# A change to a kernel

A Trainium2 kernel in raw Bass. Each change is traced through the code before it is run; then its result is given, and at the end why.

## The inputs

From the reference program:

~~~python
kernel_name = 'mk_conv_preact_d2_conv_nhwc768_r4_5d087d'
~~~

The reference program's inputs, by name, type and shape:

~~~text
x: float32 [16, 32, 32, 192]
L0_conv_w_qkv: float32 [576, 192]
L0_conv_b_qkv: float32 [576]
L0_conv_w_proj: float32 [192, 192]
L0_conv_b_proj: float32 [192]
L0_conv_rel_pos_h: float32 [63, 16]
L0_conv_rel_pos_w: float32 [63, 16]
L1_conv_registers: float32 [16, 192]
L1_conv_qkv_w: float32 [576, 192]
L1_conv_qkv_b: float32 [576]
L1_conv_out_w: float32 [192, 192]
L1_conv_out_b: float32 [192]
~~~

## The kernel

This version passes the check below. Parts that the changes do not touch are left out, as marked.

~~~python
import concourse.bass as bass
from concourse import mybir
from contextlib import ExitStack
B, H, W, C = 16, 32, 32, 192
S = H * W
NH, D = 12, 16
G, GH = 3, 4
TT = S // 128
CH = C // 2
REG = 16
KW = S + 32
WIN = 7
EPS = 1e-5
BIG = 60000.0
ROWS_MAX = (96, 112)
ROWS = 113
GC = GH * D
CG = C // 32
RELS = 4
QD, VAR, SLOTS = S // 4, 4, 3
PHASES = (2 * G, G)
UNITS = (2 * G * TT, G * (TT + 1))
STEPS = (UNITS[0] * 2, G * (2 + TT * GH))
ITEMS = (GH * 4 * 2, GH * TT)
HALF_UNITS = (6, 9)
SCORES, JOBS = (4, 3), 3
JOB_BANKS = ((4, 5, 7), (3, 4, 5))
TAIL = 3
RING = 2
def is_image(image, n):
    return isinstance(image, int) and image == n
def start_row(q):
    return min(max(q - WIN // 2, 0), H - WIN)
def key_rows(qt):
    return start_row(4 * qt), start_row(4 * qt + 3) + WIN
def query_rows(kt):
    seen = [q for q in range(H) if start_row(q) <= 4 * kt + 3 and start_row(q) + WIN > 4 * kt]
    return seen[0], seen[-1] + 1
def max_jobs(layer, image, part):
    return [("max", layer, image, part, n) for n in range(ITEMS[layer] + 1)]
def rel_jobs(image, g):
    return [("rel", 0, image, g, n) for n in range(RELS)]
def stat_jobs(layer, image):
    return [("stat", layer, image, 0, n) for n in range(2)]
MOVES = ("fill", "ask")
def fill(image, phase):
    return "fill", 0, image, phase, 0
def ask(image, phase):
    return "ask", 0, image, phase, 0
def cost(job):
    return {"rel": 4, "stat": 1, "max": (7, 5)[job[1]]}[job[0]]
def evenly(jobs, first, end):
    total, at, placed = sum(cost(job) for job in jobs), 0, []
    for job in jobs:
        placed.append((first + at * (end - first) // total, job))
        at += cost(job)
    return placed
def plan(steps, placed):
    after, jobs = [[] for _ in range(steps)], []
    for place, job in sorted(placed, key=lambda p: p[0]):
        if job[0] in MOVES:
            after[place].append((0, job, None))
            continue
        before = jobs[len(jobs) - JOBS] if len(jobs) >= JOBS else None
        after[place].append((len(jobs), job, before))
        jobs.append(job)
    return after
def in_turn(*jobs):
    return plan(len(jobs), list(enumerate(jobs)))
def last_job(after):
    jobs = [job for entries in after for _, job, _ in entries if job[0] not in MOVES]
    return jobs[-1] if jobs else None
def plan_l0(image, i1, n0):
    half = ITEMS[0] // 2
    placed = evenly(max_jobs(0, image, 2)[half:], 0, 10)
    placed += evenly(max_jobs(0, image, 3), 23, 41) + evenly(max_jobs(0, image, 4), 41, 59)
    placed += evenly(max_jobs(0, image, 5), 59, 76)
    placed += [(12 + n, job) for n, job in enumerate(rel_jobs(image, 2))]
    placed += [(16 * p - 33, ask(image, p)) for p in (3, 4, 5)] + [(16 * p - 32, fill(image, p)) for p in (3, 4, 5)]
    if i1 is not None:
        placed += evenly(max_jobs(1, i1, 0), 10, 23) + evenly(max_jobs(1, i1, 1), 77, 94)
    if n0 is not None:
        placed += [(40 + 10 * n, job) for n, job in enumerate(stat_jobs(0, n0))]
    return plan(STEPS[0], placed)
def plan_l1(image, i0, n0):
    last = [(65 + 5 * n, job) for n, job in enumerate(stat_jobs(1, i0) if i0 is not None else [])]
    if n0 is None:
        return plan(STEPS[1], evenly(max_jobs(1, image, 2), 5, 60) + last)
    placed = evenly(max_jobs(1, image, 2), 0, 25)
    placed += [(8 + n, job) for n, job in enumerate(rel_jobs(n0, 0))]
    placed += [(17 + n, job) for n, job in enumerate(rel_jobs(n0, 1))]
    placed += [(4, ask(n0, 0)), (5, ask(n0, 1)), (14, ask(n0, 2))]
    placed += [(11, fill(n0, 0)), (11, fill(n0, 1)), (20, fill(n0, 2))]
    placed += evenly(early_maxes(n0), 25, STEPS[1] - TAIL)
    return plan(STEPS[1], placed + last)
def early_maxes(image):
    return max_jobs(0, image, 0) + max_jobs(0, image, 1) + max_jobs(0, image, 2)[:ITEMS[0] // 2]
def first_phases(image, *more):
    return in_turn(*[ask(image, p) for p in range(SLOTS)], *rel_jobs(image, 0), fill(image, 0), fill(image, 1),
                   *rel_jobs(image, 1), fill(image, 2), *early_maxes(image), *more)
def block_stages(i0, i1, n0):
    if i1 is not None:
        yield "prep", 1, i1, []
    if i0 is not None:
        if n0 is not None:
            yield "stats", 0, n0, []
        yield "main", 0, i0, plan_l0(i0, i1, n0)
        yield "out", 0, i0, []
    else:
        yield "jobs", 1, i1, in_turn(*max_jobs(1, i1, 0), *max_jobs(1, i1, 1))
    if n0 is not None:
        yield "prep", 0, n0, []
    if i0 is not None:
        yield "stats", 1, i0, []
    if i1 is not None:
        yield "main", 1, i1, plan_l1(i1, i0, n0)
        yield "out", 1, i1, []
    else:
        yield "jobs", 0, n0, first_phases(n0, *stat_jobs(1, i0))
def before_loop():
    yield "stats", 0, 0, []
    yield "jobs", 0, 0, in_turn(*stat_jobs(0, 0))
    yield "prep", 0, 0, []
    yield "jobs", 0, 0, first_phases(0)
    yield from block_stages(0, None, 1)
def after_loop():
    yield from block_stages(B - 1, B - 2, None)
    yield from block_stages(None, B - 1, None)
def attention_kernel(nc, x, wqkv0, bqkv0, wo0, bo0, relh, relw, regs, wqkv1, bqkv1, wo1, bo1, out):
    F32, F16 = mybir.dt.float32, mybir.dt.float16
    ALU, ACT, AX = mybir.AluOpType, mybir.ActivationFunctionType, mybir.AxisListType
    WQKV, BQKV, WO, BO = (wqkv0, wqkv1), (bqkv0, bqkv1), (wo0, wo1), (bo0, bo1)
# ... lines 133 to 135 left out
    with ctx:
        def sb(name, shape, dt=F32):
            return ctx.enter_context(nc.sbuf_tensor(name, shape, dt))
        def sem(name):
            return ctx.enter_context(nc.semaphore(name))
        def sems(name):
            return [sem(f"{name}_l0"), sem(f"{name}_l1")]
        AR = sb("AR", [128, SLOTS, VAR, 2, GH, QD], F16)
        K0 = sb("K0", [128, NH, S], F16)
        A1, K1 = sb("A1", [128, NH, S], F16), sb("K1", [128, NH, KW], F16)
        queries = nc.dram_tensor("queries", (G, 2, D, 4, GH, QD), F16).ap()
        biases = nc.dram_tensor("biases", (G, 2, 32, 2, 4, GH, QD), F16).ap()
        mid = nc.dram_tensor("mid", (B, 128, TT, C), F32).ap()
        V = [sb(f"V{n}", [128, TT, NH, D + 1]) for n in range(2)]
# ... lines 150 to 152 left out
        xin = sb("xin", [128, TT, C])
        xres = sb("xres", [128, TT, C])
        xn = sb("xn", [128, 2, S])
        oraw = sb("oraw", [128, G, S])
        flat = oraw[:].rearrange("p g n -> p (g n)")
        HI = flat[:, 0:G * S // 2].bitcast(F16).rearrange("p (g n) -> p g n", g=G)
        LO = flat[:, G * S // 2:G * S].bitcast(F16).rearrange("p (g n) -> p g n", g=G)
        WT = [sb(f"WT{n}", [CH + 1, 2, 3 * C]) for n in range(2)]
        WOT = [sb(f"WOT{n}", [CH + 1, 2, C]) for n in range(2)]
        ident = sb("ident", [128, 128])
        gmat = sb("gmat", [CH, CH])
        Z = sb("Z", [128, 2, 2, 48, 4], F16)
        QA = sb("QA", [128, 2, GH, QD], F16)
# ... lines 166 to 175 left out
        negone = sb("negone", [CH, 2])
        mx = sb("mx", [128, ITEMS[0] // 2, 2])
        mxc = [sb("mxc0", [128, ITEMS[0] // 2]), sb("mxc1", [128, ITEMS[1]])]
        mrow = [sb("mrow0", [ITEMS[0] // 2, SLOTS, 128], F16), sb("mrow1", [ITEMS[1], G, 128], F16)]
        rcp = sb("rcp", [128, 2, 4, NH])
        wnat = flat[0:GC, 0:9 * C].rearrange("p (m c) -> p m c", m=9)
# ... lines 182 to 192 left out
        P = ctx.enter_context(nc.psum_tensor("P", [128, 8, 512], F32))
        def banks(a, n, rows=128):
            return P[0:rows, a:a + n, :].rearrange("p b n -> p (b n)")
# ... lines 196 to 198 left out
        stat_used = sems("stat_used")
        nb_done = sems("nb_done")
        xT_done = sems("xT_done")
        xn_act, xn_dve = sems("xn_act"), sems("xn_dve")
        qk_done = sems("qk_done")
        hi_done, lo_done = sems("hi_done"), sems("lo_done")
        v_done = sems("v_done")
        vc_done = sems("vc_done")
        q_in = [sem(f"q_in_set{k}") for k in range(2)]
        k_in = [[sem(f"k_in_l{m}_set{k}") for k in range(2)] for m in range(2)]
        rel_done, relhi_done, rello_done = sem("rel_done"), sem("relhi_done"), sem("rello_done")
        queries_out = [sem(f"queries_out_set{k}") for k in range(2)]
        biases_out = [sem(f"biases_out{g}") for g in range(G)]
        qa_in = [sem(f"qa_in{g}") for g in range(G)]
        ar_in = [sem(f"ar_in{p}") for p in range(PHASES[0])]
        ones_done, ones_again = sems("ones_done"), sem("ones_again")
        mid_out, mid_in = sem("mid_out"), sem("mid_in")
        smax_done = sems("smax_done")
        smax_used = sems("smax_used")
        comb_done = sem("comb_done")
        mrow_in = [[sem(f"mrow_in{p}_l{n}") for p in range(PHASES[n])] for n in range(2)]
# ... lines 220 to 224 left out
        rcp_done = sems("rcp_done")
        on_done = sems("on_done")
        ob_done = sems("ob_done")
        obc_done = sems("obc_done")
        y_done = sems("y_done")
        res_done = sems("res_done")
        out_in = sem("out_in")
        PER_ITEMS = [PHASES[n] * (ITEMS[n] + 1) for n in range(2)]
        PER_Q, PER_K, PER_QA, PER_AR = 12 * 16, 12 * 16, 4 * 16, 6 * 16
        PER_QUERIES, PER_BIASES = (8 * 16, 16 * 16), 4 * 16
        PER_MROW = (VAR * 16, 16)
        SUM_STEPS, POOL_STEPS = 3 * TT - 2, 3 * TT - 2 + 5
        ROWS_IN = (8 + NH - 1 + 12) * 16
        w_in = sems("w_in")
        tab_in = sem("tab_in")
        scratch_zero = sem("scratch_zero")
        consts_done = sem("consts_done")
        rows_done = sem("rows_done")
        rows_in = sem("rows_in")
# ... lines 244 to 255 left out
        def qk_cols(t, k):
            return t[:, 0:2 * C].rearrange("p (g k c) -> p g k c", g=G, k=2)[:, :, k, :]
        def run_stages(eng, stage):
            for s in before_loop():
                stage(*s)
            with eng.Fori(1, B - 1) as i:
                for s in block_stages(i, i - 1, i + 1):
                    stage(*s)
            for s in after_loop():
                stage(*s)
        def consumed(job):
            kind, layer, image, part, n = job
            if kind == "rel":
                return rello_done, (image * G + part) * RELS + n + 1
            if kind == "stat":
                return stat_used[layer], image * 2 + n + 1
            return smax_used[layer], image * PER_ITEMS[layer] + part * (ITEMS[layer] + 1) + n + 1
        def rel_view(bank, n, operand):
            table, part = n // 2, 8 * (n % 2)
            t = operand[:, table, :, :].rearrange("p h (l w) -> p h l w", w=16)
            if table == 0:
                return bank.rearrange("p (l h w) -> p h l w", l=8, h=GH), t[:, :, part:part + 8, :]
            return bank.rearrange("p (w h l) -> p h l w", w=8, h=GH), t[:, :, :, part:part + 8]
        def rows_to_operands(queue, L, im, part, copies, done, take_wait=None):
            def wait(ready, groups):
                queue.wait_ge(ready[L], im * G + groups)
                if take_wait:
                    take_wait((hi_done, lo_done).index(ready) + (0 if groups == 1 else 2))
            for k, (lo, hi) in enumerate(((0, 1), (1, G))):
                for n, (dst, r, src) in enumerate(copies):
                    if n == 0:
                        wait(hi_done, hi)
                    elif src is LO and copies[n - 1][2] is HI:
                        wait(lo_done, hi)
                    for j in range(GH):
                        row = part * GC + D * j
                        queue.dma_start(dst[r:r + D, GH * lo + j:GH * hi:GH, 0:S],
                                        src[row:row + D, lo:hi, :]).then_inc(done[k], 16)
        def blocked(t):
            return t.rearrange("p (v l w) -> p l v w", v=2, w=16)
        def as_image(t):
            return t.rearrange("p (l v w) -> p l v w", v=2, w=16)
        @block.sync
        def _(sp):
            sp.dma_start(xin[:], x_t[0]).then_inc(xin_in, 16)
            for n in range(2):
                if n:
# ... lines 303 to 311 left out
                if n == 0:
                    for k, t in enumerate((relh, relw)):
                        for copy in range(8):
                            sp.dma_start(rtab[:, k, copy * D:(copy + 1) * D], t).then_inc(tab_in, 16)
# ... lines 316 to 318 left out
            def static_rows():
# ... lines 320 to 326 left out
                    sp.dma_start(A1[r:r + 32, :, :],
                                 mask[:, n:n + 1, :].broadcast_to((32, NH, S))).then_inc(rows_in, 16)
                for h in range(NH):
                    sp.dma_start(K1[112:113, h, :], ones).then_inc(rows_in if h < NH - 1 else out_in, 16)
                sp.wait_ge(regkv_done, 1)
                for r, src in ((0, rhi), (16, rlo), (32, rhi)):
                    for j in range(GH):
                        sp.dma_start(K1[r:r + D, j:NH:GH, S:KW], src[D * j:D * j + D, :, :]).then_inc(rows_in, 16)
            def query_blocks(im, g):
                sp.wait_ge(queries_out[min(g, 1)], (im + 1) * PER_QUERIES[min(g, 1)])
                for a in range(4):
                    sp.dma_start(QA[32 * a:32 * a + 32, g % 2, :, :],
                                 queries[g, :, :, a, :, :].rearrange("s d h n -> (s d) h n")).then_inc(qa_in[g], 16)
            def biases_away(im, g):
                for s, (t, ready) in enumerate(((relhi, relhi_done), (rello, rello_done))):
                    sp.wait_ge(ready, (im * G + g + 1) * RELS)
                    for table in range(2):
                        sp.dma_start(biases[g, table, :, s].rearrange("k a h n -> k a (h n)"),
                                     t[:, table, :, :]).then_inc(biases_out[g], 16)
            def fill_slot(im, p):
                g, half = p // 2, p % 2
                if p >= SLOTS:
                    sp.wait_ge(st_done[0], im * STEPS[0] + (p - SLOTS + 1) * STEPS[0] // PHASES[0])
                else:
                    sp.wait_ge(biases_out[g], (im + 1) * PER_BIASES)
                for table in range(2):
                    for b in range(2):
                        rows_ = biases[g, table, D * b:D * b + D, :, 2 * half:2 * half + 2, :, :]
                        rows_ = rows_.rearrange("k s a h n -> (k s) (a h n)")
                        same = slice(2 * b, 2 * b + 2) if table == 0 else slice(b, VAR, 2)
                        sp.dma_start(AR[32 * table:32 * table + 32, p % SLOTS, same, :, :, :],
                                     rows_.unsqueeze(1).broadcast_to((32, 2, 2 * GH * QD))).then_inc(ar_in[p], 16)
            def operands_out(im):
                for k, (lo, hi) in enumerate(((0, 1), (1, G))):
                    if k:
                        query_blocks(im, 0)
                    for s, (t, ready) in enumerate(((HI, hi_done), (LO, lo_done))):
                        sp.wait_ge(ready[0], im * G + hi)
                        for g in range(lo, hi):
                            for j in range(GH):
                                sp.dma_start(queries[g, s, :, :, j, :],
                                             t[D * j:D * j + D, g, :].rearrange("d (a n) -> d a n", a=4)
                                             ).then_inc(queries_out[k], 16)
            def moves(job):
                what, layer, image, part, n = job
                if what == "fill":
                    fill_slot(image, part)
                    if part == 2:
                        query_blocks(image, 2)
                if what == "rel" and n == RELS - 1:
                    biases_away(image, part)
                if what == "max" and n == ITEMS[layer]:
                    sp.wait_ge(*consumed(job))
                    if layer == 0:
                        for v in range(VAR):
                            sp.dma_start(AR[96:97, part % SLOTS, v, :, :, :],
                                         mrow[0][:, part % SLOTS, :]).then_inc(mrow_in[0][part], 16)
                    else:
                        sp.dma_start(A1[ROWS_MAX[1]:ROWS_MAX[1] + 1, GH * part:GH * part + GH, :],
                                     mrow[1][:, part, :]).then_inc(mrow_in[1][part], 16)
            def stage(kind, L, im, after):
                if kind == "prep":
                    if L == 0:
                        filled = im * PER_AR
                        for p in range(0 if is_image(im, 0) else PHASES[0]):
                            sp.wait_ge(ar_in[p], filled)
                        operands_out(im)
                        query_blocks(im, 1)
                    else:
                        rows_to_operands(sp, L, im, 0, ((A1, 0, HI), (A1, 16, HI), (A1, 32, LO)), q_in)
                    if L == 0 and is_image(im, 0):
                        static_rows()
                if kind == "main" and L == 0 and not is_image(im, B - 1):
                    if not is_image(im, 0):
                        sp.wait_ge(out_in, im * 16)
                    sp.dma_start(xin[:], x_t[im + 1]).then_inc(xin_in, 16)
                if kind == "main" and L == 1:
                    seen = min(im + 3, B) if isinstance(im, int) else im + 3
                    moved, stored = seen * 4, im * 16 + 16
                    sp.wait_ge(xT_done[0], moved)
                    sp.wait_ge(nb_done[0], seen)
                    sp.wait_ge(out_in, stored)
                    sp.wait_ge(mid_out, stored)
                    sp.dma_start(xin[:], mid[im]).then_inc(mid_in, 16)
                for step, entries in enumerate(after):
                    if kind == "main" and L == 0 and step == STEPS[0] // G:
                        if is_image(im, 0):
                            sp.wait_ge(rows_in, ROWS_IN)
                            sp.wait_ge(out_in, 16)
                        else:
                            moved, stored = im * 4, im * 16
                            sp.wait_ge(xT_done[1], moved)
                            sp.wait_ge(nb_done[1], im)
                            sp.wait_ge(mid_out, stored)
                        sp.dma_start(xres[:], x_t[im]).then_inc(xres_in, 16)
                    for _, job, _ in entries:
                        moves(job)
                if kind == "out" and L == 0:
                    sp.wait_ge(res_done[0], im * 4 + 4)
                    sp.dma_start(mid[im], xres[:]).then_inc(mid_out, 16)
                if kind == "out" and L == 1:
                    sp.wait_ge(res_done[1], im * 4 + 4)
                    sp.dma_start(out_t[im], xin[:]).then_inc(out_in, 16)
            run_stages(sp, stage)
            sp.wait_ge(out_in, 16 * B + 16)
        @block.gpsimd
        def _(pool):
            step = [0]
            def chained(ins):
                step[0] += 1
                ins.then_inc(pool_chain, 1)
                pool.wait_ge(pool_chain, step[0])
# ... lines 439 to 441 left out
            chained(nc.gpsimd.memset(ident[:], 0.0))
            chained(nc.gpsimd.affine_select(out=ident[:], in_=ident[:], compare_op=ALU.not_equal, fill=1.0,
                                            base=0, pattern=[[-1, 128]], channel_multiplier=1))
            chained(nc.gpsimd.memset(flip, 0.0))
            chained(nc.gpsimd.affine_select(out=flip, in_=flip, compare_op=ALU.not_equal, fill=1.0,
                                            base=-62, pattern=[[1, 63]], channel_multiplier=1))
            chained(nc.gpsimd.memset(gmat[:], 1.0 / (CG * S)))
            gv = gmat[:].rearrange("p (a b) -> p a b", b=CG)
            chained(nc.gpsimd.affine_select(out=gv, in_=gv, compare_op=ALU.is_ge, fill=0.0, base=0,
                                            pattern=[[-CG, CH // CG], [0, CG]], channel_multiplier=1))
            chained(nc.gpsimd.affine_select(out=gv, in_=gv, compare_op=ALU.is_ge, fill=0.0, base=CG - 1,
                                            pattern=[[CG, CH // CG], [0, CG]], channel_multiplier=-1))
            nc.gpsimd.memset(onecol[:], 1.0)
# ... lines 455 to 459 left out
            def static_rows():
# ... lines 461 to 468 left out
                R = WIN // 2
                for n in range(2):
                    chained(nc.gpsimd.memset(mask[:, n, :], 0.0))
                    m = mask[:, n, :].rearrange("p (a b) -> p a b", b=W)
                    def select(lo, hi, base, step_q, cm):
                        sub = m[:, lo:hi, :] if n == 0 else m[:, :, lo:hi]
                        pat = [[step_q, hi - lo], [0, W]] if n == 0 else [[0, H], [step_q, hi - lo]]
                        chained(nc.gpsimd.affine_select(out=sub, in_=sub, compare_op=ALU.is_ge, fill=-BIG,
                                                        base=base, pattern=pat, channel_multiplier=cm))
# ... lines 478 to 483 left out
            def take_wait(n=4):
                nc.gpsimd.tensor_tensor(scratch[:, n:n + 1], negone[:, 0:1], negone[:, 1:2], ALU.mult)
            def statistics(L, im):
                tt, step = nc.gpsimd.tensor_tensor, [0]
                def counted(ins):
                    step[0] += 1
                    ins.then_inc(pool_steps[L], 1)
                def wait_steps():
                    pool.wait_ge(pool_steps[L], im * POOL_STEPS + step[0])
# ... lines 493 to 517 left out
                wait_steps()
                tt(nrm[:, 3, :], nrm[:, 3, :], negone[:], ALU.mult).then_inc(nb_done[L], 1)
                assert step[0] == POOL_STEPS
            def stage(kind, L, im, after):
                if kind == "stats":
                    statistics(L, im)
                    if L == 0 and is_image(im, 0):
                        static_rows()
                if kind == "prep":
                    copies = (((K0, 64, HI), (K0, 80, HI), (K0, 97, LO)), ((K1, 0, HI), (K1, 32, HI), (K1, 16, LO)))
                    rows_to_operands(pool, L, im, 1, copies[L], k_in[L], take_wait)
                again = kind == "jobs" and any(job[0] == "rel" for e in after for _, job, _ in e)
                if again or kind == "out" and (L == 0 or not (isinstance(im, int) and im + 2 >= B)):
                    g, image = (1, im) if again else (2, im) if L == 0 else (1, im + 2)
                    pool.wait_ge(biases_out[g], (image + 1) * PER_BIASES)
                    take_wait()
                    done, count = (ones_again, im + 1) if again else (ones_done[L], im + 1)
                    nc.gpsimd.memset(xn[CH:CH + 1, 1, :], 1.0).then_inc(done, 1)
                    pool.wait_ge(done, count)
            run_stages(pool, stage)
        @block.scalar
        def _(act):
            def copy(out_, in_, scale=1.0):
                return nc.scalar.activation(out_, in_, ACT.Copy, scale=scale)
            for n in range(2):
                act.wait_ge(w_in[n], 16 * 6)
                kb = qk_cols(WT[n][CH:CH + 1, 1, :], 1)
                copy(kb, kb, D ** -0.5).then_inc(kb_done, 1)
                for t in range(24):
                    m, c = t // 2, t % 2
                    act.wait_ge(tr_done, 24 * n + t + 1)
                    if m < 6:
                        dst = qk_cols(WT[n][0:CH, c, :], m // G)[:, m % G, :]
                    elif m < 9:
                        dst = WT[n][0:CH, c, m * GC:(m + 1) * GC]
                    else:
                        dst = WOT[n][0:CH, c, (m - 9) * GC:(m - 8) * GC]
                    copy(dst, P[0:CH, t % 4, 0:GC], D ** -0.5 if m // G == 1 else 1.0).then_inc(wt_done, 1)
            prepared = []
            def rows_moved():
                while prepared:
                    pl, pi = prepared.pop()
                    for k in range(2):
                        if pl == 0:
                            act.wait_ge(queries_out[k], (pi + 1) * PER_QUERIES[k])
                        else:
                            act.wait_ge(q_in[k], (pi + 1) * PER_Q)
                        act.wait_ge(k_in[pl][k], (pi + 1) * PER_K)
            def stage(kind, L, im, after):
                if kind == "prep":
                    act.wait_ge(nb_done[L], im + 1)
                    for half in range(2):
                        act.wait_ge(xT_done[L], im * 4 + 2 * half + 1)
                        dst, src = xn[0:CH, 0, 512 * half:512 * half + 512], P[0:CH, half, :]
                        if L == 0:
                            dst, src = blocked(dst), as_image(src)
                        nc.scalar.activation(dst, src, ACT.Identity, bias=nrm[:, 3, 0:1],
                                             scale=nrm[:, 2, 0:1]).then_inc(xn_act[L], 1)
                    for m, b in enumerate((6, 4, 0)):
                        act.wait_ge(qk_done[L], im * G + m + 1)
                        copy(HI[:, m, :], banks(b, 2)).then_inc(hi_done[L], 1)
                    for n, b in enumerate((2, 3, 6, 7)):
                        act.wait_ge(v_done[L], im * 4 + n + 1)
                        copy(V[L][:, 2 * n:2 * n + 2, :, 0:D],
                             P[:, b, 0:2 * C].rearrange("p (t h d) -> p t h d", t=2, h=NH)).then_inc(vc_done[L], 1)
                    prepared.append((L, im))
                if kind == "jobs":
                    for entries in after:
                        high_parts(entries, L)
                    rows_moved()
                if kind == "main" and L == 0:
                    for step in range(STEPS[0]):
                        u, j = step // 2, 2 * (step % 2)
                        if j == 0 and u >= RING:
                            act.wait_ge(pv_done[0], im * UNITS[0] + u - RING + 1)
                        act.wait_ge(st_done[0], im * STEPS[0] + step + 1)
                        b = 2 * (step % 2)
                        nc.scalar.activation(probs[:, u % RING, j:j + 2, :], P[:, b:b + 2, :],
                                             ACT.Exp).then_inc(p_done[0], 1)
                        high_parts(after[step], L)
                        if j and u and u % TT == 0:
                            phase_out(im, u // TT - 1)
                    phase_out(im, PHASES[0] - 1)
                if kind == "main" and L == 1:
                    step = 0
                    for g in range(G):
                        for u in range(TT + 1):
                            full = g * (TT + 1) + u
                            if full >= RING:
                                act.wait_ge(pv_done[1], im * UNITS[1] + full - RING + 1)
                            for j in range(GH if u else 2):
                                act.wait_ge(st_done[1], im * STEPS[1] + step + 1)
                                n = W * (query_rows(u - 1)[1] - query_rows(u - 1)[0]) if u else 512
                                nc.scalar.activation(probs[:, full % RING, j, 0:n], P[:, step % SCORES[1], 0:n],
                                                     ACT.Exp).then_inc(p_done[1], 1)
                                high_parts(after[step], L)
                                step += 1
                            if u == HALF_UNITS[0] + 1:
                                local_out(im, g, 0)
                            if u == 0 and g:
                                local_out(im, g - 1, 1)
                    local_out(im, G - 1, 1)
                if kind == "out":
                    for half in range(2):
                        act.wait_ge(ob_done[L], im * 2 + half + 1)
                        copy(xn[0:CH, :, half * 512:(half + 1) * 512],
                             P[0:CH, 2 * half:2 * half + 2, :]).then_inc(obc_done[L], 1)
            def high_parts(entries, L):
                for at, job, _ in entries:
                    if job[0] == "ask":
                        ask_queries(job[2], job[3])
                    if job[0] == "rel":
                        act.wait_ge(rel_done, consumed(job)[1])
                        src, dst = rel_view(P[:, JOB_BANKS[L][at % JOBS], :], job[4], relhi)
                        copy(dst, src).then_inc(relhi_done, 1)
            def ask_queries(im, p):
                g, half = p // 2, p % 2
                act.wait_ge(queries_out[min(g, 1)], (im + 1) * PER_QUERIES[min(g, 1)])
                src = queries[g, :, :, 2 * half:2 * half + 2, :, :].rearrange("s d a h n -> (s d) (a h n)")
                for r, rows_ in ((64, 2 * D), (97, D)):
                    act.dma_start(AR[r:r + rows_, p % SLOTS, :, :, :, :],
                                  src[0:rows_, :].unsqueeze(1).broadcast_to((rows_, VAR, 2 * GH * QD))
                                  ).then_inc(ar_in[p], 16)
            def phase_out(im, p):
                half = p % 2
                rows_moved()
                act.wait_ge(pv_done[0], im * UNITS[0] + TT * (p + 1))
                copy(as_image(oraw[:, p // 2, half * 512:(half + 1) * 512]),
                     blocked(P[:, 6, :])).then_inc(o_done[0], 1)
            def local_out(im, g, half):
                rows_moved()
                act.wait_ge(pv_done[1], im * UNITS[1] + g * (TT + 1) + HALF_UNITS[half])
                copy(oraw[:, g, half * 512:(half + 1) * 512], P[:, 6 + half, :]).then_inc(o_done[1], 1)
            run_stages(act, stage)
        @block.vector
        def _(dve):
            V_ = nc.vector
# ... lines 655 to 715 left out
            def stage(kind, L, im, after):
                if kind == "prep":
                    dve.wait_ge(nb_done[L], im + 1)
                    for half in range(2):
                        dve.wait_ge(xT_done[L], im * 4 + 2 * half + 2)
                        dst, src = xn[0:CH, 1, 512 * half:512 * half + 512], P[0:CH, 2 + half, :]
                        if L == 0:
                            dst, src = blocked(dst), as_image(src)
                        V_.tensor_scalar(dst, src, nrm[:, 2, 1:2], nrm[:, 3, 1:2],
                                         ALU.mult, ALU.add).then_inc(xn_dve[L], 1)
                    for m, b in enumerate((6, 4, 0)):
                        dve.wait_ge(hi_done[L], im * G + m + 1)
                        V_.tensor_tensor(LO[:, m, :], banks(b, 2), HI[:, m, :],
                                         ALU.subtract).then_inc(lo_done[L], 1)
                for entries in after:
                    low_parts(entries, L)
                if kind == "out":
                    dve.wait_ge(pv_done[L], im * UNITS[L] + UNITS[L])
                    for q in range(2):
                        dve.wait_ge(ot_done[L], im * TT + 4 * q + 4)
                        src = P[:, 4 * q:4 * q + 4, 0:NH * 32].rearrange("p t (h r) -> p t h r", r=32)
                        V_.reciprocal(rcp[:, q, :, :], src[:, :, :, D]).then_inc(rcp_done[L], 1)
                        dve.wait_ge(rcp_done[L], im * 2 + q + 1)
                        V_.tensor_tensor(onorm[:, 4 * q:4 * q + 4, :].rearrange("p t (h d) -> p t h d", h=NH),
                                         src[:, :, :, 0:D],
                                         rcp[:, q, :, :].unsqueeze(3).broadcast_to((128, 4, NH, D)),
                                         ALU.mult).then_inc(on_done[L], 1)
                    acc = xres if L == 0 else xin
                    if L == 0:
                        dve.wait_ge(xres_in, im * 16 + 16)
                    else:
                        dve.wait_ge(mid_in, im * 16 + 16)
                    for b in range(4):
                        dve.wait_ge(y_done[L], im * 4 + b + 1)
                        y = P[:, 4 + b, 0:2 * C].rearrange("p (t c) -> p t c", t=2)
                        V_.tensor_tensor(acc[:, 2 * b:2 * b + 2, :], y, acc[:, 2 * b:2 * b + 2, :],
                                         ALU.add).then_inc(res_done[L], 1)
            run_stages(dve, stage)
        @block.tensor
        def _(pe):
            mm = nc.tensor.matmul
            def chunks(out_, lhs, rhs):
                mm(out_, lhs(CH, 0), rhs(CH, 0), start=True, stop=False)
                return mm(out_, lhs(CH + 1, 1), rhs(CH + 1, 1), start=False, stop=True)
# ... lines 760 to 784 left out
            def project(L, im):
# ... lines 786 to 790 left out
                for half in range(2):
                    for c in range(2):
                        for t in range(4):
                            last = nc.tensor.transpose(P[0:CH, 2 * c + half, 128 * t:128 * t + 128],
                                                       src[:, 4 * half + t, c * CH:(c + 1) * CH], ident[:])
                        last.then_inc(xT_done[L], 1)
                y_read()
                if L == 1 and not is_image(im, 0):
# ... lines 799 to 817 left out
            def y_read():
                while unread_y:
                    yl, yi = unread_y.pop()
                    pe.wait_ge(res_done[yl], yi * 4 + 4)
            def banks_read(k):
                for ql, qi in unread_qkv:
                    if k == 0:
                        pe.wait_ge(lo_done[ql], qi * G + G)
                    else:
                        pe.wait_ge(vc_done[ql], qi * 4 + 2 * k)
                if k == 2:
                    unread_qkv.clear()
            def run_job(bank, job, before):
# ... lines 831 to 846 left out
                if what == "rel":
                    if n == 0:
                        pe.wait_ge(qa_in[part], (image + 1) * PER_QA)
                        if part:
                            pe.wait_ge(biases_out[part - 1], (image + 1) * PER_BIASES)
                    q = QA[:, part % 2, :, :].rearrange("p h (l w) -> p h l w", w=16)
                    table = n // 2
# ... lines 854 to 861 left out
                if n == 0 and layer == 0:
                    if part in (0, 2):
                        pe.wait_ge(k_in[0][part // 2], (image + 1) * PER_K)
                    if is_image(image, 0):
                        pe.wait_ge(rows_in, ROWS_IN)
                        pe.wait_ge(out_in, 16)
                    pe.wait_ge(ar_in[part], (image + 1) * PER_AR)
                if n == 0 and layer == 1 and part < 2:
# ... lines 870 to 893 left out
            def run_jobs(entries, L):
                for at, job, before in entries:
                    if job[0] not in MOVES:
                        banks_read(2)
                        run_job(P[:, JOB_BANKS[L][at % JOBS], :], job, before)
            def jobs_read(after):
                job = last_job(after)
                if job:
                    pe.wait_ge(*consumed(job))
            def attend_global(im, after):
                y_read()
                def use(u):
                    p, kt = u // TT, u % TT
                    pe.wait_ge(p_done[0], im * STEPS[0] + 2 * u + 2)
                    if u == 0:
                        banks_read(2)
                    elif kt == 0:
                        pe.wait_ge(o_done[0], im * PHASES[0] + p)
                    for j in range(GH):
                        last = mm(P[32 * j:32 * j + D + 1, 6, :], V[0][:, kt, GH * (p // 2) + j, :],
                                  probs[:, u % RING, j, :], start=(kt == 0), stop=(kt == TT - 1))
                    last.then_inc(pv_done[0], 1)
                for u in range(UNITS[0]):
# ... lines 917 to 919 left out
                    if u == 2 * TT - 1:
                        pe.wait_ge(biases_out[2], (im + 1) * PER_BIASES)
                    for k in range(2):
                        step = 2 * u + k
                        if step >= 2:
                            pe.wait_ge(p_done[0], im * STEPS[0] + step - 1)
                        if step < 2:
                            banks_read(step)
# ... lines 928 to 937 left out
            def attend_local(im, after):
                y_read()
                ends, step = [], 0
                def use(full):
                    g, u = full // (TT + 1), full % (TT + 1)
                    pe.wait_ge(p_done[1], im * STEPS[1] + ends[full])
                    slot = full % RING
                    if full == 0:
# ... lines 946 to 961 left out
                for full in range(UNITS[1]):
# ... lines 963 to 965 left out
                    for j in range(GH if u else 2):
                        if step >= SCORES[1]:
                            pe.wait_ge(p_done[1], im * STEPS[1] + step - SCORES[1] + 1)
                        if step < 2:
                            banks_read(step)
# ... lines 971 to 975 left out
                        else:
                            lo, hi = (W * r for r in query_rows(u - 1))
                            last = mm(bank[:, 0:hi - lo], K1[0:ROWS, h, 128 * (u - 1):128 * u],
                                      A1[0:ROWS, h, lo:hi], start=True, stop=True)
                        last.then_inc(st_done[1], 1)
                        run_jobs(after[step], 1)
# ... lines 982 to 986 left out
                jobs_read(after)
            def deliver(L, im):
                for t in range(TT):
                    if t % 4 == 0:
                        pe.wait_ge(o_done[L], im * 6 + 5 + t // 4)
                    for g in range(G):
                        last = nc.tensor.transpose(P[:, t, 128 * g:128 * g + 128],
                                                   oraw[:, g, 128 * t:128 * t + 128], ident[:])
                    last.then_inc(ot_done[L], 1)
                for q in range(2):
                    pe.wait_ge(on_done[L], im * 2 + q + 1)
                    for t in range(4 * q, 4 * q + 4):
                        for c in range(2):
                            last = nc.tensor.transpose(P[0:CH, 2 * q + c, 128 * (t % 4):128 * (t % 4) + 128],
                                                       onorm[:, t, c * CH:(c + 1) * CH], ident[:])
                    last.then_inc(ob_done[L], 1)
                if L == 0 or not (isinstance(im, int) and im + 2 >= B):
                    pe.wait_ge(ones_done[L], im + 1)
                for b in range(4):
                    pe.wait_ge(obc_done[L], im * 2 + b // 2 + 1)
                    for t in (2 * b, 2 * b + 1):
                        last = chunks(P[:, 4 + b, (t % 2) * C:(t % 2 + 1) * C],
                                      lambda k, s: xn[0:k, s, 128 * t:128 * t + 128],
                                      lambda k, s: WOT[L][0:k, s, :])
                    last.then_inc(y_done[L], 1)
                if L == 0:
                    unread_y.append((L, im))
            def stage(kind, L, im, after):
                if kind == "prep":
                    project(L, im)
                if kind == "jobs":
                    y_read()
                    for k in range(3 if unread_qkv else 0):
                        banks_read(k)
                    for entries in after:
                        run_jobs(entries, L)
                    jobs_read(after)
                    if any(job[0] == "rel" for entries in after for _, job, _ in entries):
                        again[0] += 1
                        pe.wait_ge(ones_again, again[0])
                if kind == "main" and L == 0:
                    attend_global(im, after)
                if kind == "main" and L == 1:
                    attend_local(im, after)
                if kind == "out":
                    deliver(L, im)
            run_stages(pe, stage)
_INS = ["x", "L0_conv_w_qkv", "L0_conv_b_qkv", "L0_conv_w_proj", "L0_conv_b_proj", "L0_conv_rel_pos_h",
        "L0_conv_rel_pos_w", "L1_conv_registers", "L1_conv_qkv_w", "L1_conv_qkv_b", "L1_conv_out_w",
        "L1_conv_out_b"]
def kernel(**inputs):
# ... lines 1038 to 1043 left out
    for name in _INS:
        a = _np.ascontiguousarray(inputs[name])
        arrays[f"in_{name}_dram"] = a
        args.append(nc.dram_tensor(f"in_{name}_dram", a.shape, _mybir.dt.from_np(a.dtype), kind="ExternalInput").ap())
    out = nc.dram_tensor("out_0_dram", (B, H, W, C), _mybir.dt.float32, kind="ExternalOutput").ap()
# ... lines 1049 to 1052 left out
~~~

## The check

Each version is built for the chip and then run in the instruction-level simulator with its race detector on. The run must end, and the outputs must be finite and agree with the reference within bounds. A version can fail by a data race, a semaphore race, a deadlock, NaN or inf, wrong values, a read of memory that it has not written, or a refusal by the build. The simulator fills memory that was never written with NaN and refuses most reads of bytes that still belong to an earlier tile.

## Change 1, to the kernel above

~~~diff
--- before.py
+++ after.py
@@ -27,6 +27,7 @@
 JOB_BANKS = ((4, 5, 7), (3, 4, 5))
 TAIL = 3
 RING = 2
+EARLY = 0
 def is_image(image, n):
     return isinstance(image, int) and image == n
 def start_row(q):
@@ -71,14 +72,13 @@
     jobs = [job for entries in after for _, job, _ in entries if job[0] not in MOVES]
     return jobs[-1] if jobs else None
 def plan_l0(image, i1, n0):
-    half = ITEMS[0] // 2
-    placed = evenly(max_jobs(0, image, 2)[half:], 0, 10)
-    placed += evenly(max_jobs(0, image, 3), 23, 41) + evenly(max_jobs(0, image, 4), 41, 59)
-    placed += evenly(max_jobs(0, image, 5), 59, 76)
-    placed += [(12 + n, job) for n, job in enumerate(rel_jobs(image, 2))]
+    placed = evenly(max_jobs(0, image, 2)[EARLY:], 0, 20)
+    placed += evenly(max_jobs(0, image, 3), 27, 45) + evenly(max_jobs(0, image, 4), 45, 61)
+    placed += evenly(max_jobs(0, image, 5), 61, 77)
+    placed += [(8 + n, job) for n, job in enumerate(rel_jobs(image, 2))]
     placed += [(16 * p - 33, ask(image, p)) for p in (3, 4, 5)] + [(16 * p - 32, fill(image, p)) for p in (3, 4, 5)]
     if i1 is not None:
-        placed += evenly(max_jobs(1, i1, 0), 10, 23) + evenly(max_jobs(1, i1, 1), 77, 94)
+        placed += evenly(max_jobs(1, i1, 0), 13, 32) + evenly(max_jobs(1, i1, 1), 77, 94)
     if n0 is not None:
         placed += [(40 + 10 * n, job) for n, job in enumerate(stat_jobs(0, n0))]
     return plan(STEPS[0], placed)
@@ -87,14 +87,14 @@
     if n0 is None:
         return plan(STEPS[1], evenly(max_jobs(1, image, 2), 5, 60) + last)
     placed = evenly(max_jobs(1, image, 2), 0, 25)
-    placed += [(8 + n, job) for n, job in enumerate(rel_jobs(n0, 0))]
-    placed += [(17 + n, job) for n, job in enumerate(rel_jobs(n0, 1))]
-    placed += [(4, ask(n0, 0)), (5, ask(n0, 1)), (14, ask(n0, 2))]
-    placed += [(11, fill(n0, 0)), (11, fill(n0, 1)), (20, fill(n0, 2))]
+    placed += [(2 + n, job) for n, job in enumerate(rel_jobs(n0, 0))]
+    placed += [(0, ask(n0, 0)), (5, fill(n0, 0)), (6, ask(n0, 1)), (6, fill(n0, 1))]
+    placed += [(24 + n, job) for n, job in enumerate(rel_jobs(n0, 1))]
+    placed += [(28, ask(n0, 2)), (28, fill(n0, 2))]
     placed += evenly(early_maxes(n0), 25, STEPS[1] - TAIL)
     return plan(STEPS[1], placed + last)
 def early_maxes(image):
-    return max_jobs(0, image, 0) + max_jobs(0, image, 1) + max_jobs(0, image, 2)[:ITEMS[0] // 2]
+    return max_jobs(0, image, 0) + max_jobs(0, image, 1) + max_jobs(0, image, 2)[:EARLY]
 def first_phases(image, *more):
     return in_turn(*[ask(image, p) for p in range(SLOTS)], *rel_jobs(image, 0), fill(image, 0), fill(image, 1),
                    *rel_jobs(image, 1), fill(image, 2), *early_maxes(image), *more)
@@ -207,7 +207,7 @@
         q_in = [sem(f"q_in_set{k}") for k in range(2)]
         k_in = [[sem(f"k_in_l{m}_set{k}") for k in range(2)] for m in range(2)]
         rel_done, relhi_done, rello_done = sem("rel_done"), sem("relhi_done"), sem("rello_done")
-        queries_out = [sem(f"queries_out_set{k}") for k in range(2)]
+        queries_out = [sem(f"queries_out{g}") for g in range(G)]
         biases_out = [sem(f"biases_out{g}") for g in range(G)]
         qa_in = [sem(f"qa_in{g}") for g in range(G)]
         ar_in = [sem(f"ar_in{p}") for p in range(PHASES[0])]
@@ -231,7 +231,7 @@
         out_in = sem("out_in")
         PER_ITEMS = [PHASES[n] * (ITEMS[n] + 1) for n in range(2)]
         PER_Q, PER_K, PER_QA, PER_AR = 12 * 16, 12 * 16, 4 * 16, 6 * 16
-        PER_QUERIES, PER_BIASES = (8 * 16, 16 * 16), 4 * 16
+        PER_QUERIES, PER_BIASES = 8 * 16, 4 * 16
         PER_MROW = (VAR * 16, 16)
         SUM_STEPS, POOL_STEPS = 3 * TT - 2, 3 * TT - 2 + 5
         ROWS_IN = (8 + NH - 1 + 12) * 16
@@ -333,7 +333,7 @@
                     for j in range(GH):
                         sp.dma_start(K1[r:r + D, j:NH:GH, S:KW], src[D * j:D * j + D, :, :]).then_inc(rows_in, 16)
             def query_blocks(im, g):
-                sp.wait_ge(queries_out[min(g, 1)], (im + 1) * PER_QUERIES[min(g, 1)])
+                sp.wait_ge(queries_out[g], (im + 1) * PER_QUERIES)
                 for a in range(4):
                     sp.dma_start(QA[32 * a:32 * a + 32, g % 2, :, :],
                                  queries[g, :, :, a, :, :].rearrange("s d h n -> (s d) h n")).then_inc(qa_in[g], 16)
@@ -357,22 +357,21 @@
                         sp.dma_start(AR[32 * table:32 * table + 32, p % SLOTS, same, :, :, :],
                                      rows_.unsqueeze(1).broadcast_to((32, 2, 2 * GH * QD))).then_inc(ar_in[p], 16)
             def operands_out(im):
-                for k, (lo, hi) in enumerate(((0, 1), (1, G))):
-                    if k:
+                for g in range(G):
+                    if g == 1:
                         query_blocks(im, 0)
                     for s, (t, ready) in enumerate(((HI, hi_done), (LO, lo_done))):
-                        sp.wait_ge(ready[0], im * G + hi)
-                        for g in range(lo, hi):
-                            for j in range(GH):
-                                sp.dma_start(queries[g, s, :, :, j, :],
-                                             t[D * j:D * j + D, g, :].rearrange("d (a n) -> d a n", a=4)
-                                             ).then_inc(queries_out[k], 16)
+                        sp.wait_ge(ready[0], im * G + g + 1)
+                        for j in range(GH):
+                            sp.dma_start(queries[g, s, :, :, j, :],
+                                         t[D * j:D * j + D, g, :].rearrange("d (a n) -> d a n", a=4)
+                                         ).then_inc(queries_out[g], 16)
             def moves(job):
                 what, layer, image, part, n = job
                 if what == "fill":
                     fill_slot(image, part)
-                    if part == 2:
-                        query_blocks(image, 2)
+                    if part in (0, 2):
+                        query_blocks(image, part // 2 + 1)
                 if what == "rel" and n == RELS - 1:
                     biases_away(image, part)
                 if what == "max" and n == ITEMS[layer]:
@@ -391,7 +390,6 @@
                         for p in range(0 if is_image(im, 0) else PHASES[0]):
                             sp.wait_ge(ar_in[p], filled)
                         operands_out(im)
-                        query_blocks(im, 1)
                     else:
                         rows_to_operands(sp, L, im, 0, ((A1, 0, HI), (A1, 16, HI), (A1, 32, LO)), q_in)
                     if L == 0 and is_image(im, 0):
@@ -400,14 +398,6 @@
                     if not is_image(im, 0):
                         sp.wait_ge(out_in, im * 16)
                     sp.dma_start(xin[:], x_t[im + 1]).then_inc(xin_in, 16)
-                if kind == "main" and L == 1:
-                    seen = min(im + 3, B) if isinstance(im, int) else im + 3
-                    moved, stored = seen * 4, im * 16 + 16
-                    sp.wait_ge(xT_done[0], moved)
-                    sp.wait_ge(nb_done[0], seen)
-                    sp.wait_ge(out_in, stored)
-                    sp.wait_ge(mid_out, stored)
-                    sp.dma_start(xin[:], mid[im]).then_inc(mid_in, 16)
                 for step, entries in enumerate(after):
                     if kind == "main" and L == 0 and step == STEPS[0] // G:
                         if is_image(im, 0):
@@ -421,6 +411,14 @@
                         sp.dma_start(xres[:], x_t[im]).then_inc(xres_in, 16)
                     for _, job, _ in entries:
                         moves(job)
+                    if kind == "main" and L == 1 and step == STEPS[1] // 2:
+                        seen = min(im + 3, B) if isinstance(im, int) else im + 3
+                        moved, stored = seen * 4, im * 16 + 16
+                        sp.wait_ge(xT_done[0], moved)
+                        sp.wait_ge(nb_done[0], seen)
+                        sp.wait_ge(out_in, stored)
+                        sp.wait_ge(mid_out, stored)
+                        sp.dma_start(xin[:], mid[im]).then_inc(mid_in, 16)
                 if kind == "out" and L == 0:
                     sp.wait_ge(res_done[0], im * 4 + 4)
                     sp.dma_start(mid[im], xres[:]).then_inc(mid_out, 16)
@@ -557,10 +555,10 @@
             def rows_moved():
                 while prepared:
                     pl, pi = prepared.pop()
+                    for g in range(G if pl == 0 else 0):
+                        act.wait_ge(queries_out[g], (pi + 1) * PER_QUERIES)
                     for k in range(2):
-                        if pl == 0:
-                            act.wait_ge(queries_out[k], (pi + 1) * PER_QUERIES[k])
-                        else:
+                        if pl == 1:
                             act.wait_ge(q_in[k], (pi + 1) * PER_Q)
                         act.wait_ge(k_in[pl][k], (pi + 1) * PER_K)
             def stage(kind, L, im, after):
@@ -632,7 +630,7 @@
                         copy(dst, src).then_inc(relhi_done, 1)
             def ask_queries(im, p):
                 g, half = p // 2, p % 2
-                act.wait_ge(queries_out[min(g, 1)], (im + 1) * PER_QUERIES[min(g, 1)])
+                act.wait_ge(queries_out[g], (im + 1) * PER_QUERIES)
                 src = queries[g, :, :, 2 * half:2 * half + 2, :, :].rearrange("s d a h n -> (s d) (a h n)")
                 for r, rows_ in ((64, 2 * D), (97, D)):
                     act.dma_start(AR[r:r + rows_, p % SLOTS, :, :, :, :],
~~~

### Trace

1. The hunks, in order.
 - `EARLY = 0` is a new constant.
 - `plan_l0`: all 33 phase-2 max jobs go to steps 0..20. rel(2) goes to 8..11, phases 3/4/5 to 27/45/61, and L1 part 0 to 13..32.
 - `plan_l1`: rel(0) at 2..5, ask0 at 0, fill0 at 5, ask1 and fill1 at 6, rel(1) at 24..27, ask2 and fill2 at 28.
 - `early_maxes`: no phase-2 jobs remain.
 - `queries_out` becomes one semaphore per group, with PER_QUERIES = 128. This touches `query_blocks`, `operands_out`, `rows_moved` and `ask_queries`.
 - `moves`: QA for group 1 loads at fill(0). The prep call is removed.
 - The load of `xin` from `mid[im]` moves from the start of L1 main to step 51.

2. Counts of `queries_out`. `operands_out` issues per g two parts × GH = 8 DMAs, so 8·16 = 128 per image, which matches PER_QUERIES. For g = 0, 1, 2 the waits are `hi_done`/`lo_done` ≥ im·3+g+1, and `HI[:, m]` is written in m order. `query_blocks(im, 0)` sits at g == 1, after group 0 was issued. `rows_moved` waits for all three groups before `oraw` (HI/LO) is overwritten. These counts agree.

3. Does QA get overwritten early, or too late? Slot 1 (g=1) is loaded at fill(0). Its previous reader was rel(1) of the previous image, finished before `biases_away(im-1, 1)` passed its waits on the same queue. Slot 0 is reloaded for g=2 at fill(2), which first waits `biases_out[1]`, after rel(0) and rel(1). In `first_phases`, fill0 precedes rel(1), so `qa_in[1]` is reached. In `plan_l1`, fill0 at step 5 precedes rel(1) at 24. No cycle.

4. Ties in `plan`. The sort is stable. At step 5, rel(0) n=3 was placed before fill0, so `biases_away(n0,0)` is issued before fill0 waits on `biases_out[0]`. rel(1) n=3 at 27 precedes fill2 at 28. AR counts stay 4 fill + 2 ask = 6·16 = PER_AR.

5. Max jobs against their inputs and deadlines.
 - Phase 2 ends at 32·20//33 = 19, used from score step 32.
 - Phase 3 starts at 27 (ask 15, fill 16) and ends at 27+32·18//33 = 44, used at 48.
 - Phase 4 starts at 45 (fill 32) and ends at 60, used at 64.
 - Phase 5 starts at 61 (fill 48) and ends at 76, used at 80.
 - L1 part 0 ends at 13+18 = 31, part 1 starts at 77.
 The order within each layer is kept, so `consumed` stays monotonic: the end of early work is part 1, then part 2 n=0. The first phase-2 job at step 0 waits `k_in[0][1]` and `ar_in[2]`, both issued in an earlier stage. Layer-0 and layer-1 maxes now interleave; `mx`/`mxc` use is in the omitted `low_parts`, but `mxc` and `mrow` are separate per layer. Job banks rotate through `at % JOBS` with `before` three back, so interleaving does not break reuse.

6. AR slot overwrite at L1 step 0. ask(n0,0) writes slot 0, last read by phase 3 of i0. The issuing queue has already waited all `st_done[0]` of that main stage. fill(n0,0) follows `biases_out[0]`, which follows rel matmuls issued after global attention on the tensor queue; the Trainium skill's tensor-engine page states that matmuls start and complete in program order. Closed.

7. The moved `mid` load. At step 51 it still waits `xT_done[0]`, `nb_done[0]`, `out_in`, `mid_out`; the L1 stage has 102 steps, so 51 always occurs. `mid_in` is needed only in "out". No SP move before step 51 needs the removed early waits: prep already waited `hi_done[0]` for n0, hence the projection. Closed.

8. Which waits left with the relocated phase-2 max jobs? In the passing kernel, `early_maxes` in L1 main contained part 2 n=0, where the tensor engine ran `pe.wait_ge(ar_in[part], (image + 1) * PER_AR)` with part = 2. fill(2) is issued only after `sp.wait_ge(biases_out[g], (im + 1) * PER_BIASES)` with g = 1. So that wait told the tensor engine, and through it ScalarE, that the biases of group 1 had been read out of `relhi`/`rello`. After the change no phase-2 job runs in L1 main.

9. What memory does that protect? The declarations of `relhi` and `rello` are omitted. `rel_view` and `biases_away` give them [128, 2, GH, QD] in F16, 4096 bytes per partition each if shaped like QA. `xn` is [128, 2, 1024] F32, 8192 bytes, exactly both. The Pool code waits `biases_out[g]` and then rewrites `xn[CH:CH + 1, 1, :]` to 1.0, which is needed only if rel results overwrite `xn`. So `relhi`/`rello` appear to be views of `xn`.

10. Trace L1 out for a middle block, i1 = 4, n0 = 6. At step 27 SP issues `biases_away(6, 1)`, DMA reads of relhi/rello raising `biases_out[1]` to 7·64 = 448. At out, ScalarE runs `act.wait_ge(ob_done[L], ...)` and then `copy(xn[0:CH, :, ...])`. Is there another path from `biases_out[1]` ≥ 448 to that copy?
 - rel(2)'s wait on `biases_out[part - 1]` is now, as before, in the next L0 main: too late.
 - `ar_in[0]` and `ar_in[1]` depend on `biases_out[0]` only.
 - L1 part 2's row DMA is issued at 32·25//33 = 24, before the biases DMAs.
 - ask2 waits `queries_out[1]`; `rows_moved` waits queries and K.
 - `mid_in` is issued after fill2, but VectorE waits it after `on_done`, and `ob_done` depends on `on_done`, not on `mid_in`.
 - Pool waits `biases_out[1]` and raises `ones_done[1]`, which the tensor engine waits only after the `ob_done` increments.
 No printed path orders the DMA read before the copy.

11. Correction check against other stages. L0 out has `pe.wait_ge(biases_out[2], ...)` at u == 15, so it is ordered. The "jobs" stage has `ones_again` before the next projection, so it is ordered. Only L1 out lost its path. The Trainium skill's DMA page says the completion semaphore is the ordering an author has; elapsed steps (27 to 102) are not an order. Parts of `attend_local` and `low_parts` are left out, and a wait there could close this; the printed code shows none.

12. Weighing. The semaphore counts, QA, AR, job order and the moved load all hold. The remaining fault is a write by ScalarE into `xn` in L1 out, unordered with the group-1 bias DMA reads of the same bytes. It exists on every loop block, and a detector by ordering should report it before any value is compared. The uncertainty is the inferred alias and the unseen lines. The forecast is a data race.

Verdict before the run: it fails with a data race (chance of passing: 27 in 100).

### Result

The version failed with a data race.

~~~text
RaceCondition: Single-core race (core 0)
WRITE(xn) without proper synchronization with prior op READ(xn) that updates biases_out1 to 144, but this WRITE only waited on biases_out1 >= 128. The prior op is SDMA packets on HWDGE queue of SP (qSPDynamicHW) engines 0,1,2,3,4,5,6,7,8,9,10,11,12,13,14,15 (#334 on engine 0).
Prior Instruction I-565 :  SP DMACopy wait:S[relhi_done]>=R[SP_tmp_562] out=[dt.float16@biases_set+524288:[[8192, 32], [1024, 4], [1, 1024]]] in=[dt.float16@xn_set:[[4096, 128], [1, 1], [1, 1024]]] queue=qSPDynamicHW mode=Copy oob_is_err=True cce_op=AluOpType.bypass single_packet=False ant_dge_precooked=False  update:S[biases_out1]+=16
Current Instruction I-3175 : ACT Activation wait:S[ob_done_l1]>=R[Activation_tmp_3172] out=[dt.float32@xn_set:[[2048, 96], [1024, 2], [1, 512]]] in=[dt.float32@P_set:[[4096, 96], [1, 1024]], 0, 1, 0] func=ActivationFunctionType.Copy  update:S[obc_done_l1]++1
~~~

## Trying a fix

Step 10 found this fault: I-565 is the `biases_away` read through SP, raising `biases_out1` to 144 of the 192 due for image 2, and I-3175 is ScalarE's `xn` copy in L1 out. That copy needs its own full-count wait; ordering only the tensor engine's `ones_done` wait comes too late.

~~~diff
--- before.py
+++ after.py
@@ -617,4 +617,6 @@
                     local_out(im, G - 1, 1)
                 if kind == "out":
+                    if L == 1 and not (isinstance(im, int) and im + 2 >= B):
+                        act.wait_ge(biases_out[1], (im + 3) * PER_BIASES)
                     for half in range(2):
                         act.wait_ge(ob_done[L], im * 2 + half + 1)
~~~

The wait covers all four bias DMAs of group 1 for image `im + 2` before either half of `xn` is overwritten. SP issues them during L1 main, and their inputs need nothing from the out stage, so no cycle is seen. The guard omits the wait where no later image exists. The next image's increments follow it through `relhi_done`. The main remaining risk is the new interleaving of the two layers' max jobs, whose vector code is left out. Chance of passing: 82 in 100.

The patched version passed the check.

The run confirms that the wait closes the reported race and that no other fault shows with it; the patched version was not run on a chip. It cures the fault, adds one wait on ScalarE and gives up no part of the change. "That copy needs its own full-count wait" is too strong: the tensor engine's `pe.wait_ge(ones_done[L], im + 1)`, too late where it stands, would also do if placed before the `ob_done` increments.

## Why change 1 failed

The Trainium skill's DMA page gives the rule: the full completion count is the ordering an author has. Before the change, the phase-2 jobs in L1 main supplied it, since their `ar_in` wait rested on fill 2, which SP issues only after its wait on `biases_out[1]`. On a chip nothing holds the copy back, so wrong biases could reach DRAM. The time between steps makes this unlikely (not run).

The trace in hindsight. The forecast was right, by the real cause. Steps 8 and 10 decided it, and both hold. Step 9 inferred the alias of `relhi`/`rello` with `xn` from sizes, since the declarations are left out; the message's `xn_set` with row step 4096 in float16 (8192 bytes) confirms it for `relhi`. Step 11 left open a hidden wait in `attend_local` or `low_parts`; the message shows none that reached 144. Step 5 rested partly on the omitted `low_parts`; the patched version, which keeps the interleaved jobs, passed. Step 10's traced example, image 6 at 448, is a later instance of the reported pair, image 2.

To carry over. When jobs are moved out of a stage, list the waits those jobs performed and check that each buffer those waits protected, directly or through what the awaited DMA's issuer had waited for, here `relhi` inside `xn`, still has a path from its DMA's full completion count to the next write of those bytes, in whatever stage that write comes.
